# A change to a kernel

A Trainium2 kernel in raw Bass. Each change is traced through the code before it is run; then its result is given, and at the end why.

## The inputs

From the reference program:

~~~python
kernel_name = 'mk_macaron_d1_jaxref_r8_326379'
_drawn_inputs = setup_inputs
def setup_inputs(seed: int=0):
    np.random.seed(seed)
    _w = jnp.asarray
    def _L0_attn_setup():
        import jax, jax.numpy as jnp
        import numpy as np
        H = 16
        G = 4
        MAX_POS = 128
        key = jax.random.key(seed)
        ks = jax.random.split(key, 6)
        B, T, D = (8, 128, 128)
        hd = D // H
        s = 0.02
        return {'x': jax.random.normal(ks[0], (B, T, D), jnp.float32), 'Wq': jax.random.normal(ks[1], (D, D), jnp.float32) * s, 'Wk': jax.random.normal(ks[2], (hd * G, D), jnp.float32) * s, 'Wv': jax.random.normal(ks[3], (hd * G, D), jnp.float32) * s, 'Wo': jax.random.normal(ks[4], (D, D), jnp.float32) * s, 'E': jax.random.normal(ks[5], (2 * MAX_POS - 1, hd), jnp.float32) * s}
    _L0_attn_in = _L0_attn_setup()
    def _L0_ffn_setup():
        import jax, jax.numpy as jnp
        import numpy as np
        D_MODEL = 128
        M = 64
        INNER = 16
        key = jax.random.key(seed)
        ks = jax.random.split(key, 9)
        def init(k, shape, fan_in):
            bound = 1.0 / np.sqrt(fan_in)
            return jax.random.uniform(k, shape, jnp.float32, -bound, bound)
        x = jax.random.normal(ks[0], (16, 512, D_MODEL), dtype=jnp.float32)
        Win = init(ks[1], (D_MODEL, M), D_MODEL)
        bin_ = init(ks[2], (M,), D_MODEL)
        W1 = init(ks[3], (M, INNER), 1)
        b1 = init(ks[4], (M, INNER), 1)
        W2 = init(ks[5], (M, INNER), INNER)
        b2 = init(ks[6], (M,), INNER)
        Wout = init(ks[7], (M, D_MODEL), M)
        bout = init(ks[8], (D_MODEL,), M)
        return {'x': x, 'Win': Win, 'bin_': bin_, 'W1': W1, 'b1': b1, 'W2': W2, 'b2': b2, 'Wout': Wout, 'bout': bout}
    _L0_ffn_in = _L0_ffn_setup()
    _d = {'L0_attn_x': _L0_attn_in['x'], 'L0_attn_Wq': _L0_attn_in['Wq'], 'L0_attn_Wk': _L0_attn_in['Wk'], 'L0_attn_Wv': _L0_attn_in['Wv'], 'L0_attn_Wo': _L0_attn_in['Wo'], 'L0_attn_E': _L0_attn_in['E'], 'L0_ffn_Win': _L0_ffn_in['Win'], 'L0_ffn_bin_': _L0_ffn_in['bin_'], 'L0_ffn_W1': _L0_ffn_in['W1'], 'L0_ffn_b1': _L0_ffn_in['b1'], 'L0_ffn_W2': _L0_ffn_in['W2'], 'L0_ffn_b2': _L0_ffn_in['b2'], 'L0_ffn_Wout': _L0_ffn_in['Wout'], 'L0_ffn_bout': _L0_ffn_in['bout']}
    _x0 = _d['L0_attn_x']
    _d['L0_attn_x'] = jax.random.normal(jax.random.fold_in(jax.random.key(seed), 1), (2, 1024, 128), dtype=_x0.dtype)
    del _x0
    return _d
def setup_inputs(seed=0):
    import zlib
    import numpy as np
    out = dict(_drawn_inputs(seed))
    spreads = {}
    factors = {'L0_attn_Wq': 8.0,
     'L0_attn_Wk': 8.0,
     'L0_attn_Wv': 8.0,
     'L0_attn_Wo': 8.0,
     'L0_attn_E': 8.0,
     'L0_ffn_bin_': 8.0}
    for name, (base, spread) in spreads.items():
        noise = np.random.default_rng([zlib.crc32(name.encode()), seed]).standard_normal(out[name].shape)
        drawn = base * np.exp(spread * noise) if base else spread * noise
        out[name] = jnp.asarray(drawn.astype(out[name].dtype))
    for name, factor in factors.items():
        out[name] = (out[name] * factor).astype(out[name].dtype)
    return out
~~~

## The kernel

This version passes the check below. Parts that the changes do not touch are left out, as marked.

~~~python
from contextlib import ExitStack
import concourse.bass as bass
from concourse import mybir
F32 = mybir.dt.float32
BF16 = mybir.dt.bfloat16
ALU = mybir.AluOpType
ACT = mybir.ActivationFunctionType
AX_X = mybir.AxisListType.X
P = 128
B, T, D = 2, 1024, 128
H, G, HD = 16, 4, 8
REACH = 127
NE = 2 * REACH + 1
M, INNER = 64, 16
EPS = 1e-5
NT = B * T // P
QT = T // P
UNITS = B * H // 2
BANK = 512
NEAR = 3 * P
QEW = 256
SLOT = P + 4 * P * QEW + P
SETS = 3
QSETS = 5
KSETS = 2
QE_SLOTS = 4
HB = 64
Q_PART = (0, 0, 0, 1, 2, 1)
K_PART = (2, 1, 0, 0, 0, 1)
KS = HD * len(Q_PART)
KM = KS + 3
PE_UNITS = (9, 10, 6, 9)
ACT_UNITS = 4
OWN_UNITS = tuple(INNER - n - ACT_UNITS for n in PE_UNITS)
ACT_ORDER = ((0, 9, 1, 2, 10, 3, 4, 11, 5, 6, 12, 7, 8),
# ... lines 36 to 44 left out
ACT_FIRST = 11
PE_FIRST = sum(j < PE_UNITS[1] for j in ACT_ORDER[1][:ACT_FIRST])
S_LEAD = 11
Q_LEAD = 27
M_LEAD = 3
Q_FIRST = 16
# ... lines 51 to 55 left out
RELU_SLOT = S_SLOT + 2
RELUS = (2, 2, 2, 2, 2)
SUM_SLOT = RELU_SLOT + len(RELUS)
assert sum(RELUS) == len(ACT_ORDER[2]) and SUM_SLOT < SLOTS
OUT_BANK = 1
# ... lines 61 to 106 left out
def relus_of(n):
    if not RELU_SLOT <= n < SUM_SLOT:
        return ()
    first = sum(RELUS[:n - RELU_SLOT])
    return ACT_ORDER[2][first:first + RELUS[n - RELU_SLOT]]
def wait(eng, sem, value):
    if value > 0:
        eng.wait_ge(sem, value)
# ... lines 115 to 136 left out
    quarter = j // 2
    return quarter, quarter % 2, 4 * (quarter // 2) + 2 * (j % 2)
def macaron_attention(nc, x, w_rows, w_channels, E_t, e_masks, k_shift, b_out, out):
    with ExitStack() as ctx:
        def sb(name, shape, dt):
# ... lines 142 to 148 stand in the diff
        ident = sb("ident", [P, P], F32)
        x1 = sb("x1", [P, NT, D], F32)
        attn = sb("attn", [P, QT, B * D], F32)
        v_all = sb("v_all", [P, B, G, QT, 32], F32)
        w_row = sb("w_row", [P, M + D + 3 * G * HD + D], F32)
        at_q, at_k, at_v, at_o = M, M + D, M + D + 2 * G * HD, M + D + 3 * G * HD
        win = w_row[:, 0:M]
        w_sorted = sb("w_sorted", [P, D + 2 * G * HD], F32)
        wq, wk = w_sorted[:, 0:D], w_sorted[:, D:]
# ... lines 158 to 169 left out
        q_set = sb("q_set", [P, QSETS, 2, T], BF16)
        k_set = sb("k_set", [P, KSETS, 2, T], BF16)
        qe_stage = sb("qe_stage", [P, 2, QT, QEW], F32)
        q_last = sb("q_last", [P, 2, 4, 4], F32)
        probs = sb("probs", [P, 8, BANK], F32)
# ... lines 175 to 185 left out
        w2_diag = sb("w2_diag", [P, max(PE_UNITS), P], F32)
# ... lines 187 to 199 left out
        def parts3(i):
            return part(i, 3 * T, BF16).rearrange("p (s t) -> p s t", s=3)
        x_in = [tiles(0), tiles(2)]
        xn, xn_t, x_biased = [tiles(1), None], [part(1, T), None], [tiles(1), tiles(2)]
        xn[1], xn_t[1] = tiles(2), part(2, T)
        hidden = qe_stage[:, 0].rearrange("p t w -> p (t w)").rearrange("p (j t) -> p j t", j=4)
        hidden_dve = part(1, ACT_UNITS * BANK).rearrange("p (j t) -> p j t", j=ACT_UNITS)
        hidden_own, h_pre = part(1, BANK), part(1, BANK)
        s_t, g_sum, g_t = [[part(1, BANK), late_rows[:, BANK * i:BANK * i + BANK]] for i in range(3)]
        norms = sb("norms", [P, 10 * NT], F32)
        stats = norms[:, 0:6 * NT].rearrange("p (t s) -> p t s", t=NT)
# ... lines 211 to 214 left out
        q_split = [parts3(0), late_rows[:].bitcast(BF16).rearrange("p (s t) -> p s t", s=3)]
        ones = part(0, 2 * BANK, BF16)[0:3 * QT * B, :]
# ... lines 217 to 228 left out
        channels_loaded = sem("channels_loaded")
        e_loaded = sem("e_loaded")
        bout_loaded = sem("bout_loaded")
        w_sorted_ready = sem("w_sorted_ready")
# ... lines 233 to 252 left out
        h_by_act = sem("h_by_act")
        h_used = sem("h_used")
# ... lines 255 to 262 left out
        v_in_psum = sem("v_in_psum")
        q_scaled = sem("q_scaled")
        k_shifted = sem("k_shifted")
        q_split_step = sem("q_split_step")
        k_split_step = sem("k_split_step")
        q_cut_by_act = sem("q_cut_by_act")
        q_rest_by_pool = sem("q_rest_by_pool")
        k_cut_by_act = sem("k_cut_by_act")
# ... lines 271 to 276 stand in the diff
        k_loaded = [sem(f"k_loaded{s}") for s in range(KSETS)]
        qe_stored = [sem(f"qe_stored{q}") for q in range(4)]
# ... lines 279 to 284 left out
        t_freed = sem("t_freed")
# ... lines 286 to 301 left out
        Q_LOADS, K_LOADS = 2, 4
        PARTS_STORED = 16 * 3
        def qe_done(j):
            return T_AT["qe", j][0] + 1
        NORM_BANKS = ((0, 1), (4, 5), (0, 1), (1, 2), (5, 6), (0, 1))
        Q_BANKS, K_BANKS, V_BANK = ((2, 3), (4, 1)), ((0, 1), (2, 4)), (2, 1)
        FFN_S, FFN_HIDDEN = (2, 6, 7, 2), (3, 7, 5, 3)
        FFN_OUT = ((0, 1), (4, 1), (6, 7), (0, 1))
        def dve_units_before(r):
# ... lines 311 to 316 stand in the diff
            if before is not None:
                eng.wait_ge(t_freed if before[0] == "t" else s_freed, before[1] + 1)
        @block.sync
        def _(sp):
            for c in range(2):
                sp.dma_start(x_in[c], x_dram[:, 8 * c:8 * c + 8, :]).then_inc(x_loaded[c], 16)
            sp.wait_ge(consts_ready, 3)
            sp.dma_start(qe_dram[:, 0:P], zeros[:]).then_inc(pads_written, 16)
            sp.dma_start(qe_dram[:, SLOT - P:SLOT], zeros[:]).then_inc(pads_written, 16)
            sp.dma_start(k_rows[:, KS:KM].rearrange("b r v g t -> b (r v g) t"), ones).then_inc(pads_written, 16)
            def rows_of(table, i):
                first, times = table.index(i), table.count(i)
                step = table.index(i, first + 1) - first if times > 1 else 1
                assert all(table[first + step * c] == i for c in range(times))
# ... lines 331 to 337 stand in the diff
                rows, times = rows_of(K_PART, i)
                dst = k_rows[b, 0:KS].rearrange("(r d) v g t -> (d v g) r t", d=HD)[:, rows, :]
                src = k_split[b][:, i, :].rearrange("p (o t) -> p o t", o=1).broadcast_to([2 * G * HD, times, T])
                sp.dma_start(dst, src).then_inc(k_stored, 16)
            def load_q(u):
                if u >= QSETS:
                    sp.wait_ge(t_filled, T_DONE[u - QSETS])
                if u == QT:
# ... lines 346 to 353 stand in the diff
                    sp.wait_ge(t_filled, (T_LOW_KEYS, T_DONE)[half][before])
                if group == G and half == 0:
                    sp.wait_ge(k_stored, 2 * PARTS_STORED)
                s = group % KSETS
                keys = slice(BANK * half, BANK * half + BANK)
                for base in (0, HB):
                    sp.dma_start(k_set[base:base + KM, s, :, keys], k_rows[group // G, :, :, group % G, keys]
                                 ).then_inc(k_loaded[s], 16)
            def store_qe(u, quarter):
                h, half = quarter % 2, quarter // 2
                sp.wait_ge(t_freed, qe_done(QT * u + 2 * quarter + 1))
                wait(sp, bias_loaded[quarter], 16 * (u - QE_SLOTS + 1))
                z = 4 * (u % QE_SLOTS) + quarter
                dst = qe_dram[z, P:P + 4 * P * QEW].rearrange("(t p w) -> p t w", p=P, w=QEW)
                sp.dma_start(dst, qe_stage[:, h, 4 * half:4 * half + 4, :]).then_inc(qe_stored[quarter], 16)
            def load_skewed(u, half):
                if u >= SETS:
                    sp.wait_ge(t_filled, (T_LOW_BIAS, T_DONE)[half][u - SETS])
                for h in range(2):
                    quarter = 2 * half + h
                    sp.wait_ge(qe_stored[quarter], 16 * u + 16)
                    z = 4 * (u % QE_SLOTS) + quarter
                    src = bass.AP(qe_dram.tensor, z * SLOT + P - 1, [[QEW - 1, P], [P * QEW, 4], [1, NEAR]])
                    sp.dma_start(bias[:, u % SETS, h, 4 * half:4 * half + 4, 0:NEAR], src).then_inc(bias_loaded[quarter], 16)
            def max_rows(u):
                sp.wait_ge(s_freed, S_AT["max", u][0] + 1)
                for base in (0, HB):
                    row = base + KS
# ... lines 382 to 406 stand in the diff
            load_skewed(1, 1)
            load_k(1, 0)
            load_k(1, 1)
            load_q(4)
            for quarter in range(4):
                store_qe(2, quarter)
            sp.wait_ge(x_new, 4)
            load_skewed(2, 0)
            max_rows(0)
            for i in range(3):
                sp.wait_ge(*((q_cut_by_act, i + 1) if i < 2 else (q_rest_by_pool, 2)))
                store_q(1, i)
                sp.wait_ge(*((k_cut_by_act, i + 1) if i < 2 else (k_rest_by_pool, 2)))
                store_k(1, i)
            sp.wait_ge(v_in_psum, 2)
# ... lines 422 to 442 left out
            for c in range(4):
                sp.wait_ge(x_new, 4 + c + 1)
                sp.dma_start(out_dram[:, 4 * c:4 * c + 4, :], xn[c // 2][:, 4 * (c % 2):4 * (c % 2) + 4, :]).then_inc(out_stored, 16)
            sp.wait_ge(out_stored, 64)
        @block.gpsimd
        def _(pool):
# ... lines 449 to 460 left out
            pool.memset(v_all[:, :, :, :, HD:HD + 1], 1.0).then_inc(v_cleared, 1)
            def rstd_of(r):
                for c in range(2):
                    cols = slice(QT * (r % B) + 4 * c, QT * (r % B) + 4 * c + 4)
                    pool.wait_ge(var_ready, 2 * r + c + 1)
                    pool.tensor_tensor(rstd[:, cols], var_eps[:, cols], minus_half[:, cols], ALU.pow
                                       ).then_inc(rstd_ready, 1)
            def x_biased_of(b, src):
# ... lines 469 to 478 stand in the diff
            pool.wait_ge(bout_halved, 1)
            for b in range(B):
# ... lines 481 to 489 stand in the diff
                pool.wait_ge(t_freed, qe_done(QT * u + 2 * quarter + 1))
                wait(pool, bias_fixing, 3 * (4 * (u - 2) + quarter + 1))
                pool.tensor_copy(q_last[:, u % 2, quarter, :],
                                 qe_stage[:, h, 4 * half:4 * half + 4, NE - 1:NE].rearrange("p t o -> p (t o)")
                                 ).then_inc(q_last_ready, 1)
            def fix(u, quarter):
                h, half = quarter % 2, quarter // 2
                rows = bias[:, u % SETS, h, 4 * half:4 * half + 4, :]
                left, right = rows[:, :, 0:P], rows[:, :, 2 * P:NEAR]
# ... lines 499 to 512 left out
            def max_rests(u):
                pool.wait_ge(max_step, 5 * u + 1)
                pool.tensor_copy(max_part[:, 0, :], row_max[:]).then_inc(max_step, 1)
                pool.wait_ge(max_step, 5 * u + 2)
                pool.tensor_tensor(max_rest[:], row_max[:], max_part[:, 0, :], ALU.subtract).then_inc(max_step, 1)
                pool.wait_ge(max_step, 5 * u + 3)
                pool.tensor_copy(max_part[:, 1, :], max_rest[:]).then_inc(max_step, 1)
                pool.wait_ge(max_step, 5 * u + 4)
                pool.tensor_tensor(max_part[:, 2, :], max_rest[:], max_part[:, 1, :], ALU.subtract).then_inc(max_step, 1)
# ... lines 522 to 524 left out
            def rests_of_parts():
                pool.wait_ge(v_in_psum, B)
                for parts, value, rest, cut, rest_made in ((q_split, q32, q_rest, q_cut_by_act, q_rest_by_pool),
# ... lines 528 to 530 left out
            def last_parts():
                for parts, rest, cut, rest_made in ((q_split, q_rest, q_cut_by_act, q_rest_by_pool),
                                                    (k_split, k_rest, k_cut_by_act, k_rest_by_pool)):
                    pool.wait_ge(cut, 2)
# ... lines 535 to 548 stand in the diff
            pool.wait_ge(v_in_psum, 1)
            pool.wait_ge(k_split_step, 4)
# ... lines 551 to 555 left out
            for quarter in range(4):
                keep_last(2, quarter)
# ... lines 558 to 565 left out
            clear_rest(2, 1)
            keep_last(3, 0)
# ... lines 568 to 577 stand in the diff
                        keep_last(v + 3, quarter)
                    for quarter in range(2):
                        fix(v + 3, quarter)
                if v + 4 < UNITS:
                    keep_last(v + 4, 0)
            pool.wait_ge(t_filled, T_DONE[UNITS - 3])
            rstd_of(4)
            x_biased_of(0, x1[:, 0:QT, :])
            rstd_of(5)
            pool.wait_ge(t_filled, T_DONE[UNITS - 2])
            x_biased_of(1, x1[:, QT:2 * QT, :])
        @block.scalar
        def _(act):
            def xn_t_copy(r):
                b = r % B
                act.wait_ge(xnt_in_psum, 2 * r + 1)
                act.copy(xn_t[b][:, 0:BANK], ps[:, NORM_BANKS[r][0], :]).then_inc(xnt_by_act, 1)
                if r == 0:
                    act.wait_ge(xnt_in_psum, 2)
                    act.copy(xn_t[b][:, BANK:T], ps[:, NORM_BANKS[r][1], :]).then_inc(xnt_by_act, 1)
            def s_copy(r):
                act.wait_ge(s_in_psum, r + 1)
                act.activation(s_t[r % B], ps[:, FFN_S[r], :], ACT.Identity, bias=bin_c).then_inc(s_by_act, 1)
            def relus(r, order):
                if order:
                    act.wait_ge(s_by_act, r + 1)
                    if r == 2:
                        for quarter in range(4):
                            act.wait_ge(qe_stored[quarter], 16 * UNITS)
                        act.wait_ge(q_last_ready, 4 * UNITS)
                for j in order:
                    if j < PE_UNITS[r]:
                        n = sum(PE_UNITS[:r]) + j
                        if n >= 4:
                            act.wait_ge(h_used, n - 3)
                        dst, done = hidden[:, n % 4, :], h_by_act
                    else:
                        room_no = j - PE_UNITS[r]
                        if r:
                            act.wait_ge(g_step, dve_units_before(r - 1)
                                        + DVE_ORDER[r - 1].index(PE_UNITS[r - 1] + room_no) + 1)
                        dst, done = hidden_dve[:, room_no, :], h_for_dve
                    act.activation(dst, s_t[r % B], ACT.Relu, bias=b1_c[:, j:j + 1],
                                   scale=w1_c[:, j:j + 1]).then_inc(done, 1)
            def scale_q(b):
                for c in range(2):
                    act.wait_ge(q_in_psum, 2 * b + c + 1)
                    act.mul(q32[b][:, c * BANK:(c + 1) * BANK], ps[:, Q_BANKS[b][c], :], (1.0 / HD) ** 0.5
                            ).then_inc(q_scaled, 1)
# ... lines 627 to 631 left out
            def cut(i):
                for parts, value, rest, done, rest_made in ((q_split, q32, q_rest, q_cut_by_act, q_rest_by_pool),
# ... lines 634 to 636 left out
                    else:
                        act.wait_ge(*((q_scaled, 4) if parts is q_split else (k_shifted, 4)))
                    act.copy(parts[1][:, i, :], (value, rest)[i][1]).then_inc(done, 1)
            act.dma_start(w_row[:], w_rows).then_inc(rows_loaded, 16)
            act.dma_start(w_chan[:], w_channels).then_inc(channels_loaded, 16)
# ... lines 642 to 644 left out
            act.dma_start(kshift[:], k_shift.rearrange("(h d) o -> d h o", d=HD), allow_slow_non_contiguous=True).then_inc(e_loaded, 16)
            xn_t_copy(0)
            act.wait_ge(channels_loaded, 16)
            s_copy(0)
            relus(0, ACT_ORDER[0])
            xn_t_copy(1)
            s_copy(1)
            relus(1, ACT_ORDER[1][:ACT_FIRST])
            xn_t_copy(2)
# ... lines 654 to 660 stand in the diff
                quarter, h, qt = qe_tile(j % QT)
                act.wait_ge(t_filled, number + 1)
                wait(act, qe_stored[quarter], 16 * u)
                wait(act, q_last_ready, 4 * (u - 1) + quarter + 1)
                act.copy(qe_stage[:, h, qt:qt + 2, :].rearrange("p t w -> p (t w)"), ps[:, from_bank, :]).then_inc(t_freed, 1)
            def exponents(n, t):
# ... lines 667 to 670 left out
                act.activation(probs[:, 4 * (n % 2) + t, :], ps[:, from_bank, :], ACT.Exp).then_inc(t_freed, 1)
            def copy_out(u):
# ... lines 673 to 675 left out
                act.copy(o_raw[:], ps[:, OUT_BANK, :]).then_inc(o_copied, 1)
            def attention_rows(c):
                number, from_bank, _ = T_AT["at", c]
                act.wait_ge(t_filled, number + 1)
                dst = at_t[:].rearrange("p (t o e q) -> p o e t q", t=4, o=2, e=2)[:, c]
                act.copy(dst, ps[:, from_bank, :].rearrange("p (e t q) -> p e t q", e=2, t=4)).then_inc(t_freed, 1)
            def slot(n):
                if Q_FIRST <= n + Q_LEAD < SLOTS:
                    stage_qe(n + Q_LEAD)
# ... lines 685 to 694 stand in the diff
                    cut(1)
                if n == S_SLOT + 1:
                    s_copy(2)
                for t in range(4):
                    if t == 2:
                        relus(2, relus_of(n)[:1])
                    if 0 <= n < SLOTS:
                        exponents(n, t)
                relus(2, relus_of(n)[1:])
                if n == XNT_SLOT:
# ... lines 705 to 712 stand in the diff
            dst = at_t[:].rearrange("p (t o e q) -> p o e t q", t=4, o=2, e=2)[:, 0]
            act.copy(dst, ps[:, 0, :].rearrange("p (e t q) -> p e t q", e=2, t=4)).then_inc(at_by_act, 1)
            xn_t_copy(5)
            s_copy(3)
            relus(3, ACT_ORDER[3])
        @block.vector
        def _(dve):
            def moments(r, src):
                f, b = r // B, r % B
                def statistics(c):
                    if f == 0 and c == 0:
                        dve.wait_ge(x_loaded[b], 16)
                    if f > 0:
                        if r == 4:
                            dve.wait_ge(s_freed, S_AT["proj", c][0] + 1)
                        else:
                            dve.wait_ge(*((x_new, 2 * b + c + 1) if f == 1 else (x2_ready, c + 1)))
                    for t in range(4 * c, 4 * c + 4):
                        dve.bn_stats(stats[:, QT * b + t, :], src[:, t, :]).then_inc(stats_ready, 1)
                statistics(0)
                for c in range(2):
                    if c == 0:
                        statistics(1)
                    for t in range(4 * c, 4 * c + 4):
                        dve.wait_ge(stats_ready, QT * r + t + 1)
                        dve.bn_aggr(mean_var[:, QT * b + t, :], stats[:, QT * b + t, :]).then_inc(mean_ready, 1)
                    cols = slice(QT * b + 4 * c, QT * b + 4 * c + 4)
                    dve.wait_ge(mean_ready, QT * r + 4 * c + 4)
                    dve.tensor_scalar(var_eps[:, cols], mean_var[:, cols, 1:2].rearrange("p t o -> p (t o)"), EPS, None,
                                      ALU.add).then_inc(var_ready, 1)
            def normalised(r, src):
                b = r % B
                for t in range(QT):
                    if t % 4 == 0:
                        dve.wait_ge(rstd_ready, 2 * r + t // 4 + 1)
                    dve.tensor_scalar(xn[b][:, t, :], src[:, t, :], mean_var[:, QT * b + t, 0:1],
                                      rstd[:, QT * b + t:QT * b + t + 1], ALU.subtract, ALU.mult).then_inc(xn_ready, 1)
            def layer_norm(r, src):
                moments(r, src)
                normalised(r, src)
            def xn_t_copy(r):
                b = r % B
                dve.wait_ge(xnt_in_psum, 2 * r + 2)
                dve.tensor_copy(xn_t[b][:, BANK:T], ps[:, NORM_BANKS[r][1], :]).then_inc(xnt_by_dve, 1)
            def hidden_sum(r):
                b = r % B
                dve.wait_ge(s_by_act, r + 1)
                for i, j in enumerate(DVE_ORDER[r]):
# ... lines 761 to 772 left out
                    else:
                        dve.wait_ge(h_for_dve, ACT_UNITS * r + j - PE_UNITS[r] + 1)
# ... lines 775 to 783 left out
            def g_total(r):
                b = r % B
                dve.wait_ge(h_used, sum(PE_UNITS[:r + 1]))
                dve.wait_ge(g_step, dve_units_before(r + 1))
                dve.scalar_tensor_tensor(out=g_t[b], in0=ps[:, FFN_HIDDEN[r], :], scalar=b2_c, in1=g_sum[b],
                                         op0=ALU.add, op1=ALU.add).then_inc(g_ready, 1)
            def residual(r, dst):
                b = r % B
                dve.wait_ge(x_biased_ready, r + 1)
                for c in range(2):
                    dve.wait_ge(y_in_psum, 2 * r + c + 1)
                    dve.scalar_tensor_tensor(out=flat(dst[:, 4 * c:4 * c + 4, :]), in0=ps[:, FFN_OUT[r][c], :], scalar=0.5,
                                             in1=flat(x_biased[b][:, 4 * c:4 * c + 4, :]),
                                             op0=ALU.mult, op1=ALU.add).then_inc(x_new, 1)
# ... lines 798 to 805 left out
            def place_v(b):
                dve.wait_ge(v_in_psum, b + 1)
                dve.wait_ge(v_cleared, 2)
                for t in range(QT):
                    dve.tensor_copy(v_all[:, b, :, t, 0:HD],
# ... lines 811 to 818 stand in the diff
            dve.tensor_scalar(e_rel, e_rev, e_rev[:, 0:1], None, ALU.subtract).then_inc(e_step, 1)
            dve.wait_ge(e_step, 2)
# ... lines 821 to 826 stand in the diff
            dve.tensor_tensor(e_part[:, 2, :], e_rest, e_part[:, 1, :], ALU.subtract).then_inc(e_step, 1)
            dve.wait_ge(e_step, 6)
            dve.tensor_scalar(e_rows[:], e_part[:, 0, :], e_mask[:, 0:1], None, ALU.mult).then_inc(e_ready, 1)
            for i in (1, 2):
# ... lines 831 to 845 stand in the diff
            dve.wait_ge(v_in_psum, 1)
            split(k_split, k32, k_rest, k_split_step)
            hidden_sum(1)
            g_total(1)
# ... lines 850 to 855 stand in the diff
                h, qt, _ = score_tile(sc, t)
                tile = QT * h + qt
# ... lines 858 to 865 left out
                else:
                    dve.tensor_reduce(far_max[:, par, tile:tile + 1], ps[:, from_bank, :], AX_X, ALU.max).then_inc(s_freed, 1)
# ... lines 868 to 873 left out
            def max_parts(u):
# ... lines 875 to 877 left out
                dve.tensor_copy(max_row[:], ps[0:3 * 2 * QT, from_bank, 0:P]).then_inc(s_freed, 1)
            def normalise(u):
# ... lines 880 to 888 left out
                if u == 0:
                    dve.wait_ge(k_stored, 2 * PARTS_STORED)
                    dve.wait_ge(k_rest_by_pool, 2)
                for h in range(2):
                    cols = D * b + HD * (2 * (u % QT) + h)
                    dst = attn[:].rearrange("p (t c) d -> p c t d", c=2)[:, :, :, cols:cols + HD]
                    dve.tensor_tensor(dst, o[:, h, :, :, 0:HD], r[:, h].broadcast_to([P, 2, 4, HD]),
                                      ALU.mult).then_inc((attn_ready, s_freed)[h], 1)
            def add_attention(b, c, from_bank, done):
                cols = flat(x1_of[b][:, 4 * c:4 * c + 4, :])
                dve.tensor_tensor(cols, ps[:, from_bank, :], cols, ALU.add).then_inc(done, 1)
            def slot(n):
                for t in range(4):
# ... lines 902 to 909 left out
                            add_attention(0, n - AT_SLOT - 2, from_bank, s_freed)
                    if 0 <= n + S_LEAD < SLOTS:
# ... lines 912 to 920 stand in the diff
                    layer_norm(4, x1_of[0])
                if n == XNT_SLOT:
                    xn_t_copy(4)
                if n == RELU_SLOT + 1:
                    hidden_sum(2)
                if n == SUM_SLOT:
                    g_total(2)
            for n in range(-S_LEAD, SLOTS + 2):
                slot(n)
            dve.wait_ge(at_in_psum, 2)
            dst = at_t[:].rearrange("p (t o e q) -> p o e t q", t=4, o=2, e=2)[:, 1]
            dve.tensor_copy(dst, ps[:, 1, :].rearrange("p (e t q) -> p e t q", e=2, t=4)).then_inc(at_by_dve, 1)
# ... lines 933 to 942 left out
        def _(pe):
            def transposes(r):
                b = r % B
                for c in range(2):
                    for t in range(4 * c, 4 * c + 4):
                        pe.wait_ge(xn_ready, QT * r + t + 1)
                        last = pe.transpose(ps[:, NORM_BANKS[r][c], P * (t % 4):P * (t % 4) + P], xn[b][:, t, :], ident[:])
                    last.then_inc(xnt_in_psum, 1)
# ... lines 951 to 954 left out
            def bottleneck(r):
                b = r % B
                copied(r if r < B else r + B)
                for h in range(2):
                    last = pe.matmul(ps[M * h:M * h + M, FFN_S[r], :], win, xn_t[b][:, h * BANK:(h + 1) * BANK],
                                     start=True, stop=True)
                last.then_inc(s_in_psum, 1)
            def hidden_sum(r, units):
                for j in units:
                    n = sum(PE_UNITS[:r]) + j
                    pe.wait_ge(diag_ready, j + 1)
                    pe.wait_ge(h_by_act, n + 1)
                    pe.matmul(ps[:, FFN_HIDDEN[r], :], w2_diag[:, j, :], hidden[:, n % 4, :],
                              start=(j == 0), stop=(j == PE_UNITS[r] - 1)).then_inc(h_used, 1)
            def widen(r):
                b = r % B
                pe.wait_ge(g_ready, r + 1)
                for t in range(QT):
                    rows = slice(M * (t // 4), M * (t // 4) + M)
                    last = pe.matmul(ps[:, FFN_OUT[r][t // 4], P * (t % 4):P * (t % 4) + P],
# ... lines 975 to 998 stand in the diff
            bottleneck(0)
            transposes(1)
            hidden_sum(0, range(PE_UNITS[0]))
            bottleneck(1)
            pe.wait_ge(channels_loaded, 16)
            widen(0)
            hidden_sum(1, range(PE_FIRST))
            transposes(2)
# ... lines 1007 to 1020 stand in the diff
                                     e_rows[rows, :], start=True, stop=True)
                last.then_inc(t_filled, 1)
            def scores(sc, t, g):
                entry = S_AT["score", sc, t]
                u = sc // QT
                s, ks = u % QSETS, u // 2 % KSETS
                h, qt, tiles = score_tile(sc, t)
                rows = slice(HB * g, HB * g + KS)
# ... lines 1029 to 1035 left out
            def exponents(n, t):
# ... lines 1037 to 1042 left out
                rows = slice(HB * g, HB * g + 64)
                first = True
                for i in range(4):
                    qt = 2 * i + odd
                    if abs(qt - kt) <= 1:
                        w = (kt - qt + 1) * P
                        for h in range(2):
# ... lines 1050 to 1052 left out
                            first = False
                rows = slice(HB * g, HB * g + KM)
                queries = q_set[rows, qs, :, :].rearrange("p h (t o e q) -> p h t o e q", o=2, e=2, q=64)
                cut = len(range(odd, kt, 2))
                for variant, a, b in ((1, 0, cut), (0, cut, 4)):
                    if a < b:
# ... lines 1059 to 1062 left out
                        first = False
            def weigh(n):
# ... lines 1065 to 1068 left out
                for t in range(4):
                    odd, g = queries_of(kt, t)
                    strip = 32 * (2 * odd + g)
                    last = pe.matmul(ps[strip:strip + 32, OUT_BANK, :], v_all[:, u // QT, u // 2 % G, kt, :],
# ... lines 1073 to 1081 left out
            def outputs_to_rows(u):
# ... lines 1083 to 1085 left out
                for c in range(4):
                    last = pe.transpose(ps[:, entry[1], P * c:P * c + P], o_raw[:, P * c:P * c + P], ident[:])
                last.then_inc(s_filled, 1)
            def attention_t(b, c, to_bank, done):
                for chunk in range(4):
                    last = pe.transpose(ps[:, to_bank, P * chunk:P * chunk + P],
                                        attn[:, 4 * c + chunk, b * D:b * D + D], ident[:])
                last.then_inc(done, 1)
            def project_out(c, to_bank, done):
                for t in range(4 * c, 4 * c + 4):
                    last = pe.matmul(ps[:, to_bank, P * (t % 4):P * (t % 4) + P],
# ... lines 1097 to 1116 left out
            def slot(n):
# ... lines 1118 to 1129 left out
                for t in range(4):
                    if t == 3:
# ... lines 1132 to 1137 left out
                        if n in (AT_SLOT + 2, AT_SLOT + 3):
                            c = n - AT_SLOT - 2
                            pe.wait_ge(t_freed, T_AT["at", 1][0] + 1)
                            entry = S_AT["proj", c]
# ... lines 1142 to 1155 stand in the diff
                    pe.wait_ge(v_ready, NT)
                if n == XNT_SLOT:
                    pe.wait_ge(s_freed, S_AT["max", UNITS - 1][0] + 1)
# ... lines 1159 to 1161 left out
                hidden_sum(2, [j for j in relus_of(n - 1) if j < PE_UNITS[2]])
                if n == SUM_SLOT + 1:
                    widen(2)
            pe.wait_ge(q_scaled, 2)
            pe.wait_ge(k_shifted, 2)
# ... lines 1167 to 1176 stand in the diff
            pe.wait_ge(s_freed, S_AT["out", UNITS - 1][0] + 1)
            for c in range(2):
# ... lines 1179 to 1187 left out
def kernel(L0_attn_x, L0_attn_Wq, L0_attn_Wk, L0_attn_Wv, L0_attn_Wo, L0_attn_E, L0_ffn_Win, L0_ffn_bin_,
# ... lines 1189 to 1194 left out
    win, wq, wk, wv, wo = (np.asarray(L0_ffn_Win), np.asarray(L0_attn_Wq).T, np.asarray(L0_attn_Wk).T,
# ... lines 1196 to 1199 left out
    for base in (0, HB):
# ... lines 1201 to 1221 left out
~~~

## The check

Each version is built for the chip and then run in the instruction-level simulator with its race detector on. The run must end, and the outputs must be finite and agree with the reference within bounds. A version can fail by a data race, a semaphore race, a deadlock, NaN or inf, wrong values, a read of memory that it has not written, or a refusal by the build. The simulator fills memory that was never written with NaN and refuses most reads of bytes that still belong to an earlier tile.

## Change 1, to the kernel above

~~~diff
--- before.py
+++ after.py
@@ -142,7 +142,7 @@
             return ctx.enter_context(nc.sbuf_tensor(name, shape, dt))
         def sem(name):
             return ctx.enter_context(nc.semaphore(name))
-        q_rows = nc.dram_tensor("q_rows", [B, KS, H, T], BF16, kind="Internal").ap()
+        q_rows = nc.dram_tensor("q_rows", [B, len(Q_PART), P, T], BF16, kind="Internal").ap()
         k_rows = nc.dram_tensor("k_rows", [B, KM, 2, G, T], BF16, kind="Internal").ap()
         qe_dram = nc.dram_tensor("qe_dram", [QE_SLOTS * 4, SLOT], F32, kind="Internal").ap()
         ps = ctx.enter_context(nc.psum_tensor("ps", [P, 8, BANK], F32))
@@ -271,6 +271,7 @@
         k_rest_by_pool = sem("k_rest_by_pool")
         v_cleared = sem("v_cleared")
         v_ready = sem("v_ready")
+        first_loaded = sem("first_loaded")
         q_stored = sem("q_stored")
         k_stored = sem("k_stored")
         q_loaded = [sem(f"q_loaded{s}") for s in range(QSETS)]
@@ -311,6 +312,11 @@
             return sum(len(order) for order in DVE_ORDER[:r])
         def flat(v):
             return v.rearrange("p t d -> p (t d)")
+        def first_queries(eng, base, i):
+            for r in range(len(Q_PART)):
+                if Q_PART[r] == i:
+                    rows = base + HD * r
+                    eng.dma_start(q_set[rows:rows + HD, 0, :, :], q_split[0][0:2 * HD, i, :]).then_inc(first_loaded, 16)
         block = ctx.enter_context(nc.Block())
         def wait_bank(eng, entry):
             before = entry[2]
@@ -331,7 +337,7 @@
                 return slice(first, first + step * (times - 1) + 1, step), times
             def store_q(b, i):
                 rows, times = rows_of(Q_PART, i)
-                dst = q_rows[b].rearrange("(r d) a t -> (d a) r t", d=HD)[:, rows, :]
+                dst = q_rows[b, rows].rearrange("r p t -> p r t")
                 src = q_split[b][:, i, :].rearrange("p (o t) -> p o t", o=1).broadcast_to([P, times, T])
                 sp.dma_start(dst, src).then_inc(q_stored, 16)
             def store_k(b, i):
@@ -346,8 +352,9 @@
                     sp.wait_ge(q_stored, 2 * PARTS_STORED)
                 s = u % QSETS
                 for base in (0, HB):
-                    sp.dma_start(q_set[base:base + KS, s, :, :], q_rows[u // QT, :, 2 * (u % QT):2 * (u % QT) + 2, :]
-                                 ).then_inc(q_loaded[s], 16)
+                    sp.dma_start(q_set[base:base + KS, s, :, :],
+                                 q_rows[u // QT, :, 2 * HD * (u % QT):2 * HD * (u % QT) + 2 * HD, :]
+                                 .rearrange("r (d h) t -> r d (h t)", h=2)).then_inc(q_loaded[s], 16)
             def load_k(group, half):
                 if group >= KSETS:
                     before = 2 * (group - KSETS) + 1
@@ -382,25 +389,27 @@
                     sp.dma_start(q_set[row:row + 3, u % QSETS, :, :], max_row[:]).then_inc(max_rows_placed, 16)
             for i in range(3):
                 sp.wait_ge(q_split_step, (1, 3, 4)[i])
-                store_q(0, i)
+                first_queries(sp, 0, i)
             for i in range(3):
                 sp.wait_ge(k_split_step, (1, 3, 4)[i])
                 store_k(0, i)
-            sp.wait_ge(q_stored, PARTS_STORED)
-            load_q(0)
-            load_q(1)
+            store_qe(0, 0)
+            for i in range(3):
+                store_q(0, i)
+            for quarter in range(1, 4):
+                store_qe(0, quarter)
             sp.wait_ge(k_stored, PARTS_STORED)
             sp.wait_ge(pads_written, 48)
             load_k(0, 0)
             load_k(0, 1)
+            sp.wait_ge(q_stored, PARTS_STORED)
+            load_q(1)
+            load_skewed(0, 0)
+            load_skewed(0, 1)
             load_q(2)
             for quarter in range(4):
-                store_qe(0, quarter)
-            load_skewed(0, 0)
-            load_skewed(0, 1)
+                store_qe(1, quarter)
             load_q(3)
-            for quarter in range(4):
-                store_qe(1, quarter)
             sp.wait_ge(g_ready, 2)
             sp.wait_ge(v_in_psum, 1)
             load_skewed(1, 0)
@@ -469,10 +478,11 @@
                 bout_all = bout[:].rearrange("p (o d) -> p o d", o=1).broadcast_to([P, QT, D])
                 pool.tensor_tensor(x_biased[b], src, bout_all, ALU.add).then_inc(x_biased_ready, 1)
             rstd_of(0)
-            rstd_of(1)
             pool.wait_ge(channels_loaded, 16)
             pool.wait_ge(ident_ready, 1)
             for j in range(max(PE_UNITS)):
+                if j == 3:
+                    rstd_of(1)
                 pool.tensor_scalar(w2_diag[:, j, :], ident[:], w2_c[:, j:j + 1], None, ALU.mult).then_inc(diag_ready, 1)
             pool.wait_ge(bout_loaded, 16)
             pool.tensor_scalar(bout[:], bout[:], 0.5, None, ALU.mult).then_inc(bout_halved, 1)
@@ -481,9 +491,10 @@
                 pool.wait_ge(x_loaded[b], 16)
                 x_biased_of(b, x_in[b])
             pool.wait_ge(rows_loaded, 16)
-            for dst, a, b in ((wq, at_q, at_k), (wk, at_k, at_v)):
-                pool.tensor_copy(dst.rearrange("p (d h) -> p d h", d=HD), w_row[:, a:b].rearrange("p (h d) -> p d h", d=HD)
-                                 ).then_inc(w_sorted_ready, 1)
+            pool.tensor_copy(wq.rearrange("p (u d h) -> p u d h", d=HD, h=2),
+                             w_row[:, at_q:at_k].rearrange("p (u h d) -> p u d h", d=HD, h=2)).then_inc(w_sorted_ready, 1)
+            pool.tensor_copy(wk.rearrange("p (d h) -> p d h", d=HD), w_row[:, at_k:at_v].rearrange("p (h d) -> p d h", d=HD)
+                             ).then_inc(w_sorted_ready, 1)
             rstd_of(2)
             def keep_last(u, quarter):
                 h, half = quarter % 2, quarter // 2
@@ -535,14 +546,15 @@
                     pool.tensor_tensor(parts[1][:, 2, :], rest[1], parts[1][:, 1, :], ALU.subtract).then_inc(rest_made, 1)
             for quarter in range(4):
                 keep_last(0, quarter)
-            rstd_of(3)
-            for quarter in range(4):
-                keep_last(1, quarter)
+            pool.wait_ge(first_loaded, 16 * 2 * len(Q_PART))
             pool.wait_ge(q_stored, PARTS_STORED)
             clear_rest(0, 0)
             pool.wait_ge(k_stored, PARTS_STORED)
             pool.wait_ge(pads_written, 48)
             clear_rest(0, 1)
+            rstd_of(3)
+            for quarter in range(4):
+                keep_last(1, quarter)
             for quarter in range(4):
                 fix(0, quarter)
             pool.wait_ge(g_ready, 2)
@@ -568,10 +580,12 @@
             for v in range(UNITS):
                 if v + 3 < UNITS:
                     keep_last(v + 3, 1)
+                if v == 0:
+                    max_rests(1)
                 if v + 2 < UNITS:
                     for quarter in range(2, 4):
                         fix(v + 2, quarter)
-                if v + 1 < UNITS:
+                if 1 < v + 1 < UNITS:
                     max_rests(v + 1)
                 if v + 3 < UNITS:
                     for quarter in range(2, 4):
@@ -654,7 +668,9 @@
             act.wait_ge(e_loaded, 48)
             scale_q(0)
             shift_k(0)
-            relus(1, ACT_ORDER[1][ACT_FIRST:])
+            for i in range(3):
+                act.wait_ge(q_split_step, (1, 3, 4)[i])
+                first_queries(act, HB, i)
             def stage_qe(j):
                 number, from_bank, _ = T_AT["qe", j]
                 u = j // QT
@@ -685,10 +701,8 @@
                 if n in (AT_SLOT, AT_SLOT + 1):
                     attention_rows(n - AT_SLOT)
                 if n == -S_LEAD + 1:
-                    xn_t_copy(3)
+                    scale_q(1)
                 if n == -S_LEAD + 3:
-                    scale_q(1)
-                if n == -S_LEAD + 4:
                     shift_k(1)
                     cut(0)
                 if n == -2:
@@ -705,8 +719,12 @@
                     xn_t_copy(4)
                 if n >= QT and n % QT == 0:
                     copy_out(n // QT - 1)
-            for j in range(Q_FIRST):
+            for j in range(QT):
                 stage_qe(j)
+            relus(1, ACT_ORDER[1][ACT_FIRST:])
+            for j in range(QT, Q_FIRST):
+                stage_qe(j)
+            xn_t_copy(3)
             for n in range(-S_LEAD, SLOTS + 1):
                 slot(n)
             act.wait_ge(at_in_psum, 1)
@@ -811,8 +829,14 @@
                                     ps[:, V_BANK[b], 32 * t:32 * t + 32].rearrange("p (g d) -> p g d", g=G)
                                     ).then_inc(v_ready, 1)
             x1_of = [x1[:, QT * b:QT * b + QT, :] for b in range(B)]
-            moments(0, x_in[0])
-            moments(1, x_in[1])
+            layer_norm(0, x_in[0])
+            layer_norm(1, x_in[1])
+            xn_t_copy(1)
+            dve.wait_ge(channels_loaded, 16)
+            hidden_sum(0)
+            g_total(0)
+            residual(0, x1_of[0])
+            layer_norm(2, x1_of[0])
             dve.wait_ge(e_loaded, 48)
             dve.tensor_copy(e_rev[:, NE:QEW], e_rev[:, NE - 1:NE]).then_inc(e_step, 1)
             dve.wait_ge(e_step, 1)
@@ -821,6 +845,7 @@
             dve.tensor_copy(e_part[:, 0, :], e_rel).then_inc(e_step, 1)
             dve.wait_ge(e_step, 3)
             dve.tensor_tensor(e_rest, e_rel, e_part[:, 0, :], ALU.subtract).then_inc(e_step, 1)
+            xn_t_copy(2)
             dve.wait_ge(e_step, 4)
             dve.tensor_copy(e_part[:, 1, :], e_rest).then_inc(e_step, 1)
             dve.wait_ge(e_step, 5)
@@ -831,15 +856,6 @@
                 dve.wait_ge(e_ready, i)
                 dve.scalar_tensor_tensor(out=e_rows[:], in0=e_part[:, i, :], scalar=e_mask[:, i:i + 1], in1=e_rows[:],
                                          op0=ALU.mult, op1=ALU.add).then_inc(e_ready, 1)
-            normalised(0, x_in[0])
-            normalised(1, x_in[1])
-            xn_t_copy(1)
-            dve.wait_ge(channels_loaded, 16)
-            hidden_sum(0)
-            g_total(0)
-            residual(0, x1_of[0])
-            layer_norm(2, x1_of[0])
-            xn_t_copy(2)
             dve.wait_ge(q_scaled, 2)
             split(q_split, q32, q_rest, q_split_step)
             dve.wait_ge(k_shifted, 2)
@@ -850,6 +866,7 @@
             place_v(0)
             residual(1, x1_of[1])
             layer_norm(3, x1_of[1])
+            xn_t_copy(3)
             def score_max(sc, t):
                 number, from_bank, _ = S_AT["score", sc, t]
                 u, s, par = sc // QT, sc // QT % SETS, sc // QT % 2
@@ -912,9 +929,7 @@
                         score_max(n + S_LEAD, t)
                 if (n + S_LEAD) % QT == QT - 1 and n + S_LEAD < SLOTS:
                     unit_max((n + S_LEAD) // QT)
-                if n == -S_LEAD:
-                    xn_t_copy(3)
-                if n == -S_LEAD + 5:
+                if n == -S_LEAD + 6:
                     place_v(1)
                 if n == NORM_SLOT:
                     dve.wait_ge(t_filled, T_DONE[UNITS - 3])
@@ -975,24 +990,33 @@
                                      g_t[b][rows, P * (t % 4):P * (t % 4) + P], wout[rows, :], start=True, stop=True)
                     if t % 4 == 3:
                         last.then_inc(y_in_psum, 1)
-            def project_q(b):
+            def project_q(b, some=range(2)):
                 pe.wait_ge(w_sorted_ready, 2)
                 copied(B + b)
-                for c in range(2):
+                for c in some:
                     pe.matmul(ps[:, Q_BANKS[b][c], :], wq, xn_t[b][:, c * BANK:(c + 1) * BANK],
                               start=True, stop=True).then_inc(q_in_psum, 1)
-            def project_k(b):
-                for c in range(2):
+            def project_k(b, some=range(2)):
+                for c in some:
                     if K_BANKS[b][c] in Q_BANKS[b]:
                         pe.wait_ge(q_scaled, 2 * b + Q_BANKS[b].index(K_BANKS[b][c]) + 1)
                     pe.matmul(ps[0:2 * G * HD, K_BANKS[b][c], :], wk, xn_t[b][:, c * BANK:(c + 1) * BANK],
                               start=True, stop=True).then_inc(k_in_psum, 1)
-            def project_v(b):
+            def project_v(b, some=range(QT)):
                 pe.wait_ge(q_scaled, 2 * b + Q_BANKS[b].index(V_BANK[b]) + 1)
-                for t in range(QT):
+                for t in some:
                     last = pe.matmul(ps[:, V_BANK[b], 32 * t:32 * t + 32], xn_t[b][:, P * t:P * t + P], wv,
                                      start=True, stop=True)
-                last.then_inc(v_in_psum, 1)
+                if QT - 1 in some:
+                    last.then_inc(v_in_psum, 1)
+            def second_batch(n):
+                if n == -S_LEAD:
+                    project_q(1, [1])
+                if n in (-S_LEAD + 1, -S_LEAD + 2):
+                    project_k(1, [n + S_LEAD - 1])
+                if n in (-S_LEAD + 3, -S_LEAD + 4):
+                    first = 4 * (n + S_LEAD - 3)
+                    project_v(1, range(first, first + 4))
             pe.wait_ge(ident_ready, 1)
             transposes(0)
             pe.wait_ge(rows_loaded, 16)
@@ -1007,14 +1031,15 @@
             project_q(0)
             project_k(0)
             project_v(0)
-            hidden_sum(1, range(PE_FIRST, PE_UNITS[1]))
             def qe(j):
                 entry = T_AT["qe", j]
                 u, s, g = j // QT, j // QT % QSETS, j % 2
                 quarter, h, qt = qe_tile(j % QT)
                 rows = slice(HB * g, HB * g + KS)
-                if j % QT == 0:
-                    pe.wait_ge(q_loaded[s], 16 * Q_LOADS * (u // QSETS + 1))
+                if j == 0:
+                    pe.wait_ge(first_loaded, 16 * 2 * len(Q_PART))
+                elif j % QT == 0:
+                    pe.wait_ge(q_loaded[s], 16 * Q_LOADS * (u // QSETS + (s > 0)))
                 wait_bank(pe, entry)
                 for i in range(2):
                     last = pe.matmul(ps[:, entry[1], QEW * i:QEW * i + QEW], q_set[rows, s, h, P * (qt + i):P * (qt + i) + P],
@@ -1142,14 +1167,8 @@
                             wait_bank(pe, entry)
                             project_out(c, entry[1], s_filled)
                     together(n, t)
-                if n == -S_LEAD:
-                    transposes(3)
-                if n == -S_LEAD + 2:
-                    project_q(1)
-                if n == -S_LEAD + 3:
-                    project_k(1)
-                if n == -S_LEAD + 4:
-                    project_v(1)
+                    if t == 1:
+                        second_batch(n)
                 if n == -1:
                     pe.wait_ge(q_scaled, 4)
                     pe.wait_ge(k_shifted, 4)
@@ -1167,10 +1186,13 @@
             pe.wait_ge(e_ready, 3)
             for j in range(8):
                 qe(j)
+            hidden_sum(1, range(PE_FIRST, PE_UNITS[1]))
             widen(1)
             for j in range(8, Q_FIRST):
                 qe(j)
+            transposes(3)
             pe.wait_ge(v_ready, QT)
+            project_q(1, [0])
             for n in range(-S_LEAD, SLOTS + 2):
                 slot(n)
             pe.wait_ge(attn_ready, UNITS)
~~~

### Trace

1. The hunks in order.
- `q_rows` becomes `[B, 6, P, T]`.
- New semaphore `first_loaded` and helper `first_queries` (reads `q_split[0]`, writes `q_set[:, 0]`).
- `store_q` and `load_q` use the new layout.
- SP queue: `load_q(0)` gone, `store_qe(0, *)` moved ahead of the loads, `store_qe(1, *)` before `load_q(3)`.
- Pool: `rstd_of(1)` inside the `w2_diag` loop, `wq` sort in unit order, `first_loaded` wait before `clear_rest(0, 0)`, `rstd_of(3)` later, `max_rests(1)` earlier.
- Scalar: `relus(1, ACT_ORDER[1][ACT_FIRST:])` moves from before all staging to after `stage_qe(0..7)`; `xn_t_copy(3)` and `scale_q(1)` move.
- Vector: norms go first, the e-row work later; `xn_t_copy(3)` and `place_v(1)` move.
- PE: partial projections through `second_batch`, `qe(0)` waits on `first_loaded`, `hidden_sum(1, rest)` after `qe(0..7)`, `transposes(3)` before the `v_ready` wait (banks 1, 2).

2. New q layout. The sort writes channel 16u + 2d + h from head 2u + h. `store_q` keeps the channel as `p`. `load_q(1)` takes channels 16..31 for each r, as `r d (h t)`: 6·8 = 48 rows of 2·1024, and the destination is 48 rows of `[2, T]` in the same order. `first_queries` takes partitions 0..15 as (d, h) into 8 rows of (h, t). For r = 5 the rows are base+40..47, inside KS = 48. Values agree. The differing shapes are of the kind `max_rows` already uses, [3, 2, T] from [48, 128].

3. Counts. `Q_PART` has six entries, so SP gives 6·16 and Scalar 6·16, 192 in all; PE and Pool wait for `16 * 2 * len(Q_PART)` = 192, the full total. For u = 5, s = 0, the PE wait is 16·2·(1 + 0) = 32, which `load_q(5)` alone supplies. For u = 6, s = 1, it is 64, from `load_q(1)` and `load_q(6)`. The last, u = 15, s = 0, asks 96: loads 5, 10, 15. All exact.

4. May the bias area over `q_split[0]` be overwritten while `first_queries` reads it? Pool waits for 192. SP's `load_skewed(0, 0)` waits `qe_stored[0]`, whose store waits `t_freed`, fed by staging after `qe(0)`, which waited 192. That chain closes it.

5. Deadlock at the front? SP: q and k splits, `store_qe(0, 0)` waits `t_freed` for `qe(1)`. PE reaches `qe(0)` after `project_v(0)` and `e_ready` 3; Vector makes e_rows before both splits. Scalar issues its half of `first_queries` before `stage_qe(0)`. `stage_qe(8)` needs `qe_stored[0]` at 16, issued by SP without needing Scalar's relus. `widen(1)` needs `g_ready` 2, hence the late relus, which sit before `stage_qe(8)`. `rstd_of(3)` needs `layer_norm(3)` moments, after `widen(1)`; Pool reaches it after loads already issued. `rstd_of(1)` needs only `var_ready` 3 and 4. No cycle appears in these lines.

6. `transposes(3)` writes banks 1 and 2 before `pe.wait_ge(v_ready, QT)`. Bank 2 holds V of batch 0, read by `place_v(0)`. It waits `xn_ready` ≥ 25, raised by `layer_norm(3)`, which stands on Vector after `place_v(0)` and `residual(1)`. The Trainium skill gives Vector a strict FIFO queue, and the residual's read of bank 1 is also earlier. Bank reuse is covered.

7. Bank 7 is held by `hidden_sum(1)` across `qe(0..7)` now. Formerly `qe(0..7)` was already issued with no wait on `g_total(1)`, which reads bank 7, since the `g_ready` wait is in `widen(1)` behind them. A use of bank 7 there would have raced with that read in the passing version. The T table itself is left out.

8. Second batch. `project_q(1, [0])` writes bank 4 and `[1]` bank 1, both behind `copied(3)`, a helper left out. `project_k(1, [1])` on bank 4 waits `q_scaled` 3; `project_v(1, ...)` on bank 1 waits 4. Scalar has `scale_q(1)` at slot -10, before `shift_k(1)` at -8; PE issues V at -8 and -7 and Vector places it at -5. In order.

9. The moved relus: which memory do they write? For j < `PE_UNITS[1]` = 10 the destination is `hidden[:, n % 4, :]`, n = 9 + j, and `hidden = qe_stage[:, 0]...` with 8·256 = 4·512 columns: it is the h = 0 half of the staging buffer. `ACT_ORDER[1]` has 14 entries by count (10 + 4) and 3 remain after `ACT_FIRST` = 11. Its text is left out. Printed `ACT_ORDER[0]` spreads its four Vector units early and ends in 7, 8, both PE units. On the same pattern the three left are PE units 7, 8, 9 and `PE_FIRST` = 7, consistent with the code keeping `hidden_sum(1, range(PE_FIRST, PE_UNITS[1]))`.

10. By hand with those: n = 16, 17, 18 go to slots 0, 1, 2. Slots 0 and 1 are `qe_stage[:, 0, 0:4]` (quarter 0), slots 2 and 3 are quarter 2. Scalar has just written unit 0's qe rows there by `stage_qe(0..7)`. Readers are SP's `store_qe(0, 0)` and `store_qe(0, 2)`, and Pool's `keep_last(0, 0)` and `keep_last(0, 2)`. What orders the relu behind them? Its waits are `s_by_act` 2 and `h_used` n-3 = 13, 14, 15; PE has given 9 + 7 = 16 before `transposes(2)`. Neither involves `qe_stored` or `q_last_ready`. The guard on `qe_stored` and `q_last_ready` in `relus` is under `if r == 2:` only; `stage_qe(8)` carries its own, but it stands after the relus.

11. So the activation may overwrite bytes a store DMA is still reading. A DMA has a fixed cost near 2 µs by the Trainium skill's DMA page, and `store_qe(0, 2)` is issued around the time Scalar starts the relus, behind `store_q`. Formerly these relus preceded `stage_qe(0)`, and PE's reads of hidden preceded `qe(0)`, which closed the alias. The move takes that ordering away. If instead all three remaining entries were Vector units, they would go to `hidden_dve` and nothing would collide; the printed pattern speaks against it.

12. `max_rests(1)` moved ahead of `fix(2, 2)` changes only Pool order; its own `max_step` waits, 6 to 9, stay.

13. Weighing: the layout, counts and bank moves hold. The one fault is `relus(1, ...)` writing `hidden`, the alias of `qe_stage[:, 0]`, unordered with unit 0's store DMAs and `keep_last`. The detector should report it as a race before wrong biases reach an output. The remaining doubt is the unseen `ACT_ORDER[1]`.

Verdict before the run: it fails with a data race (chance of passing: 21 in 100).

### Result

The version failed with a data race.

~~~text
RaceCondition: Single-core race (core 0)
WRITE(qe_stage) without proper synchronization with prior op READ(qe_stage) that updates qe_stored0 to 16, but this WRITE only waited on qe_stored0 >= 0. The prior op is SDMA packets on HWDGE queue of SP (qSPDynamicHW) engines 0,1,2,3,4,5,6,7,8,9,10,11,12,13,14,15 (#14 on engine 0).
Prior Instruction I-74 :  SP DMACopy wait:S[t_freed]>=2 out=[dt.float32@qe_dram_set+128:[[256, 128], [32768, 4], [1, 256]]] in=[dt.float32@qe_stage_set:[[4096, 128], [256, 4], [1, 256]]] queue=qSPDynamicHW mode=Copy oob_is_err=True cce_op=AluOpType.bypass single_packet=False ant_dge_precooked=True  update:S[qe_stored0]+=16
Current Instruction I-1525 : ACT Activation wait:S[h_used]>=13 out=[dt.float32@qe_stage_set:[[4096, 128], [1, 512]]] in=[dt.float32@late_rows_set:[[1536, 128], [1, 512]], dt.float32@w_chan_set+24:[[178, 128], [1, 1]], dt.float32@w_chan_set+8:[[178, 128], [1, 1]], 0] func=ActivationFunctionType.Relu  update:S[h_by_act]++1
~~~

## Trying a fix

Step 10 found it. I-1525, Scalar's Relu with `h_used` at 13, is n = 16, slot 0: 512 columns from the start of `qe_stage`. I-74 is `store_qe(0, 0)`, reading there until `qe_stored0` is 16. Missing: waits for quarters 0 and 2, and Pool's `keep_last`.

~~~diff
--- before.py
+++ after.py
@@ -722,4 +722,7 @@
             for j in range(QT):
                 stage_qe(j)
+            for quarter in (0, 2):
+                act.wait_ge(qe_stored[quarter], 16)
+            act.wait_ge(q_last_ready, 3)
             relus(1, ACT_ORDER[1][ACT_FIRST:])
             for j in range(QT, Q_FIRST):
~~~

Slots 0 to 2 lie in quarters 0 and 2, whose stores and third `keep_last` now finish first. Neither needs the late relus, so no deadlock should follow; the next increments of `qe_stored[0]` and `qe_stored[2]` need later staging, and Pool's fourth follows its counted three. `stage_qe(8)` still follows PE's hidden reads through `t_filled`. The remaining risk is a second fault in the moved second batch or left-out bank tables. Chance of passing: 80 in 100.

The patched version passed the check.

The run passed, which bears out the missing order; the patched version was not run on a chip. It cures the fault: Scalar now waits for both stores and three `keep_last` copies. That quarter 2 and slots 1 and 2 are concerned rests on the left-out `ACT_ORDER[1]`, and no run tested each wait alone. All three waits precede even the slot 0 relu, giving up overlap with `store_qe(0, 2)`. Waits per slot inside `relus` would also do.

## Why change 1 failed

A buffer under a second name may be written only after every reader under the first has finished. For a store DMA its completion semaphore shows that; PE's `h_used` says nothing of it. In the passing kernel no such wait was needed: the late relus preceded all staging on Scalar, and PE read their tiles before `qe(0)`, whose `t_filled` the staging awaits.

A chip would be exposed too: the DMA page makes the completion semaphore the ordering a kernel author has, and nothing in the failing version waits on it there. An overwritten row would be stored as a wrong bias; how often is not run.

The trace in hindsight. Steps 9 to 11 decided it: the alias, the slot and the guard limited to round 2. Step 9 rested on the left-out `ACT_ORDER[1]`; the message settles that n = 16, unit 7, a PE unit by `PE_UNITS[1]` = 10, is among the late entries. The other two entries are not named by it.

Step 7 holds: formerly too `qe(0..7)` was issued with no wait on `g_total(1)`, which reads bank 7. What is new is that the accumulation in bank 7 stays open across them. The T table stayed unseen; the patched version leaves these lines alone and passes.

To carry over. When a block that writes a scratch alias is moved past the first use of the buffer under its other name, list that buffer's readers, DMA stores above all, and find the wait, on the writing engine or through a chain of waits, that puts the block's writes after their completion.
